# A change to a kernel

A Trainium2 kernel in raw Bass. Each change is traced through the code before it is run; then its result is given, and at the end why.

## The inputs

The reference program's inputs, by name, type and shape:

~~~text
x: float32 [4, 1024, 1024]
ctx_512: float32 [4, 1024, 256]
L0_xattn_W_k: float32 [256, 256]
L0_xattn_b_k: float32 [256]
L0_xattn_ln_gamma: float32 [1024]
L0_xattn_ln_beta: float32 [1024]
L0_ffn_gate_w: float32 [1024, 8]
L0_ffn_w1: float32 [8, 1024, 3584]
L0_ffn_w2: float32 [8, 3584, 1024]
L0_ffn_w3: float32 [8, 1024, 3584]
~~~

## The kernel

This version passes the check below. Parts that the changes do not touch are left out, as marked.

~~~python
import concourse.bass as bass
from concourse import mybir
from contextlib import ExitStack
F32 = mybir.dt.float32
F32R = mybir.dt.float32r
I32 = mybir.dt.int32
U32 = mybir.dt.uint32
ALU = mybir.AluOpType
ACT = mybir.ActivationFunctionType
AX = mybir.AxisListType
P = 128
BATCH, SEQ, D = 4, 1024, 1024
CD = 256
E, M = 8, 3584
T = BATCH * SEQ
KT = D // P
MT = M // P
BANK = 512
UNIT = 4
UNITS = SEQ // (UNIT * P)
BT = SEQ // P
LIST = T
NOROW = T
SB = 3
PADROW = E * LIST
TAB = E * LIST + 4 * P
SLOTS = (2 * T // P + E + 2 * E) // SB
META = 32
assert SLOTS < META
LN_EPS, SIM_EPS = 1e-5, 1e-6
SIM_SCALE = 1024 ** -0.5
class Chain:
    def __init__(self, eng, sem, base, per_pass):
        self.eng, self.sem, self.base, self.n, self.per_pass = eng, sem, base, 0, per_pass
    def __call__(self, ins):
        self.n += 1
        ins.then_inc(self.sem, 1)
        self.eng.wait_ge(self.sem, self.base + self.n)
    def close(self):
        assert self.n == self.per_pass, (self.n, self.per_pass)
def attend_and_route(nc, x, ctx_in, W_k, b_k, gamma, beta, gate_w, x1_out, x2_rows, table, meta):
    RING_PRE = 2
    RING_B = 12 + UNITS * 18
    with ExitStack() as st:
        def sb(name, shape, dt=F32):
            return st.enter_context(nc.sbuf_tensor(name, shape, dt))
        def sem(name):
            return st.enter_context(nc.semaphore(name))
        xin = sb("xin", [P, UNITS, UNIT, D])
        ctxt = sb("ctxt", [P, BT, CD])
        wk_in = sb("wk_in", [P, 2, CD])
        wkT = sb("wkT", [P, 2, CD])
        bk_row = sb("bk_row", [1, CD])
        ones_row = sb("ones_row", [1, BANK])
        gam = sb("gam", [P, D])
        bet = sb("bet", [P, D])
# ... lines 57 to 59 left out
        before = sb("before", [P, P])
        ctxT = sb("ctxT", [P, 2, SEQ])
        kvT = sb("kvT", [P, 2, SEQ])
        kv = sb("kv", [P, BT, CD])
        pn = sb("pn", [P, 2, D])
        pT = sb("pT", [P, KT, UNIT * P])
        oT = sb("oT", [P, 2, UNIT * P])
        z = sb("z", [P, 2, D])
        x1 = sb("x1", [P, 2, D])
        x2 = sb("x2", [P, 2, D])
        x2T = sb("x2T", [P, 2, KT, P])
        st_a = sb("st_a", [P, UNIT, 2, 6])
        mv_a = sb("mv_a", [P, UNIT, 2])
        rs_a = sb("rs_a", [P, UNIT])
        st_s = sb("st_s", [P, 2, 2, 6])
        mv_s = sb("mv_s", [P, 2, 2])
        rs_s = sb("rs_s", [P, 2])
        st_b = sb("st_b", [P, 2, 2, 6])
        mv_b = sb("mv_b", [P, 2, 2])
        rs_b = sb("rs_b", [P, 2])
# ... lines 80 to 86 left out
        lg = sb("lg", [P, BT, E])
        pr = sb("pr", [P, BT, E])
        t0 = sb("t0", [P, BT, E])
        oh1 = sb("oh1", [P, BT, E])
        oh2 = sb("oh2", [P, BT, E])
        both = sb("both", [P, BT, E])
        m1 = sb("m1", [P, BT])
        m2 = sb("m2", [P, BT])
        mk = sb("mk", [P, BT])
        msum = sb("msum", [P, BT])
        posf = sb("posf", [P, 2, BT])
        posi = sb("posi", [P, 2, BT], I32)
        rec = sb("rec", [P, 2, BT, 2], I32)
        rowid = sb("rowid", [P, BT], I32)
        pref = sb("pref", [P, E], I32)
        preff = sb("preff", [P, E])
        eidf = sb("eidf", [P, E])
        ebase = sb("ebase", [P, E])
        lbase = sb("lbase", [P, E])
        empty = sb("empty", [P, TAB // P, 2], I32)
        zrow = sb("zrow", [1, D])
        c8 = sb("c8", [P, 12, E])
        i8 = sb("i8", [P, 2, E], I32)
        sidx = sb("sidx", [1, META, E], I32)
        sl = sb("sl", [1, 8, META, E])
        metaf = sb("metaf", [1, 4, META])
        ring = st.enter_context(nc.psum_tensor("ring", [P, 2, BANK], F32))
        simp = st.enter_context(nc.psum_tensor("simp", [P, 2, D], F32))
        rout = st.enter_context(nc.psum_tensor("rout", [P, BANK], F32))
        lgp = rout[:, 0:BT * E].rearrange("p (t e) -> p t e", e=E)
        rkp = rout[:, BT * E:2 * BT * E].rearrange("p (t e) -> p t e", e=E)
        totp = rout[:, 2 * BT * E:2 * BT * E + E]
        s_const = sem("s_const")
        s_pool = sem("s_pool")
        s_mask = sem("s_mask")
        s_init = sem("s_init")
        s_ctx = sem("s_ctx")
        s_xin = [sem(f"s_xin{i}") for i in range(UNITS)]
        s_ring = sem("s_ring")
        s_ev = sem("s_ev")
# ... lines 127 to 132 left out
        s_z1 = sem("s_z1")
        s_nmx = sem("s_nmx")
        s_exp = sem("s_exp")
        s_x1 = sem("s_x1")
        s_mvb = sem("s_mvb")
        s_rsb = sem("s_rsb")
        s_x2 = sem("s_x2")
        s_st = [sem(f"s_st{i}") for i in range(2)]
        s_lg = sem("s_lg")
        s_lgr = sem("s_lgr")
        s_pe = sem("s_pe")
        s_both = sem("s_both")
        s_rk = sem("s_rk")
        s_rec = sem("s_rec")
        s_scat = sem("s_scat")
        s_dv = sem("s_dv")
        s_pq = sem("s_pq")
        xr = x.rearrange("b (t p) d -> (b t) p d", p=P)
        outr = x1_out.rearrange("b (t p) d -> (b t) p d", p=P)
        x2r = x2_rows[0:T, :].rearrange("(t p) d -> t p d", p=P)
        block = st.enter_context(nc.Block())
        @block.sync
        def _(sp):
            sp.dma_start(wk_in[:, :, :], W_k.rearrange("(a p) c -> p a c", p=P)).then_inc(s_const, 16)
            sp.dma_start(bk_row[:, :], b_k.rearrange("(a n) -> a n", a=1)).then_inc(s_const, 16)
            sp.dma_start(gam[:, :], gamma.partition_broadcast(P)).then_inc(s_const, 16)
            sp.dma_start(bet[:, :], beta.partition_broadcast(P)).then_inc(s_const, 16)
            sp.dma_start(gw[:, :, :], gate_w.rearrange("(k p) e -> p k e", p=P)).then_inc(s_const, 16)
            with sp.Fori(0, BATCH) as b:
                sp.wait_ge(s_ev, b * RING_B)
                sp.dma_start(ctxt[:, :, :],
                             ctx_in[bass.ds(b, 1)].rearrange("b (t p) c -> p (b t) c", p=P)).then_inc(s_ctx, 16)
                for u in range(UNITS):
                    sp.wait_ge(s_x1, b * BT)
                    sp.dma_start(xin[:, u, :, :], xr[bass.ds(b * BT + u * UNIT, UNIT)].rearrange(
                        "t p d -> p t d")).then_inc(s_xin[u], 16)
                for t in range(BT):
                    sp.wait_ge(s_x1, b * BT + t + 1)
                    sp.dma_start(outr[bass.ds(b * BT + t, 1)].rearrange("t p d -> (t p) d"),
                                 x1[:, t % 2, :]).then_inc(s_st[t % 2], 16)
                    sp.wait_ge(s_x2, b * BT + t + 1)
                    sp.dma_start(x2r[bass.ds(b * BT + t, 1)].rearrange("t p d -> (t p) d"),
                                 x2[:, t % 2, :]).then_inc(s_st[t % 2], 16)
            for i in range(2):
                sp.wait_ge(s_st[i], BATCH * BT // 2 * 32)
        @block.gpsimd
        def _(pool):
            step = Chain(pool, s_pool, 0, 13)
            nc.gpsimd.memset(leps[:, :], LN_EPS).then_inc(s_mask, 1)
            nc.gpsimd.memset(seps[:, :], SIM_EPS / SIM_SCALE ** 2).then_inc(s_mask, 1)
            nc.gpsimd.memset(onesm[:, :], 1.0).then_inc(s_mask, 1)
            nc.gpsimd.memset(zrow[:, :], 0.0).then_inc(s_mask, 1)
            nc.gpsimd.memset(ones_row[:, :], 1.0).then_inc(s_mask, 1)
            nc.gpsimd.memset(mhalf[:, :], -0.5).then_inc(s_mask, 1)
            step(nc.gpsimd.memset(ident[:, :], 1.0))
            step(nc.gpsimd.affine_select(out=ident[:, :], in_=ident[:, :], compare_op=ALU.is_equal, fill=0.0,
                                         base=0, pattern=[[1, P]], channel_multiplier=-1))
            step(nc.gpsimd.memset(before[:, :], 1.0))
            step(nc.gpsimd.affine_select(out=before[:, :], in_=before[:, :], compare_op=ALU.is_gt, fill=0.0,
                                         base=0, pattern=[[1, P]], channel_multiplier=-1))
            step(nc.gpsimd.iota(pref[:, :], [[-1, E]], base=E, channel_multiplier=0))
            step(nc.gpsimd.tensor_copy(preff[:, :], pref[:, :]))
            step(nc.gpsimd.tensor_scalar(eidf[:, :], preff[:, :], -1.0, float(E), ALU.mult, ALU.add))
            step(nc.gpsimd.tensor_scalar(ebase[:, :], eidf[:, :], float(LIST), None, ALU.mult))
            step(nc.gpsimd.tensor_copy(lbase[:, :], ebase[:, :]))
            step(nc.gpsimd.iota(rowid[:, :], [[P, BT]], base=0, channel_multiplier=1))
            step(nc.gpsimd.iota(sidx[:, :, :], [[1, META], [0, E]], base=0, channel_multiplier=0))
            step(nc.gpsimd.iota(empty[:, :, 0:1], [[0, TAB // P], [0, 1]], base=NOROW, channel_multiplier=0))
            step(nc.gpsimd.iota(empty[:, :, 1:2], [[0, TAB // P], [0, 1]], base=0, channel_multiplier=0))
            step.close()
            pool.dma_start(table.rearrange("(p n) c -> p (n c)", p=P),
                           empty[:, :, :].rearrange("p n c -> p (n c)")).then_inc(s_init, 16)
            pool.wait_ge(s_mask, 6)
            pool.dma_start(x2_rows[T:T + 1, :], zrow[:, :]).then_inc(s_init, 16)
            pool.wait_ge(s_init, 32)
            with pool.Fori(0, BATCH) as b:
                step = Chain(pool, s_pq, b * (UNITS * (1 + UNIT * 2)), UNITS * (1 + UNIT * 2))
                def sim_rstd(t):
                    pool.wait_ge(s_mvs, b * BT + t + 1)
                    step(nc.gpsimd.tensor_tensor(ve[:, 4 + t % 2:5 + t % 2], mv_s[:, t % 2, 1:2], seps[:, :],
                                                 ALU.add))
                    nc.gpsimd.tensor_tensor(rs_s[:, t % 2:t % 2 + 1], ve[:, 4 + t % 2:5 + t % 2], mhalf[:, 0:1],
                                            ALU.pow).then_inc(s_rss, 1)
                def row_rstd(t):
                    pool.wait_ge(s_mvb, b * BT + t + 1)
                    step(nc.gpsimd.tensor_tensor(ve[:, 8 + t % 2:9 + t % 2], mv_b[:, t % 2, 1:2], leps[:, 0:1],
                                                 ALU.add))
                    nc.gpsimd.tensor_tensor(rs_b[:, t % 2:t % 2 + 1], ve[:, 8 + t % 2:9 + t % 2], mhalf[:, 0:1],
                                            ALU.pow).then_inc(s_rsb, 1)
                for u in range(UNITS):
                    pool.wait_ge(s_mva, b * UNITS + u + 1)
                    step(nc.gpsimd.tensor_tensor(ve[:, 0:UNIT], mv_a[:, :, 1], leps[:, :], ALU.add))
                    nc.gpsimd.tensor_tensor(rs_a[:, :], ve[:, 0:UNIT], mhalf[:, :], ALU.pow).then_inc(s_rsa, 1)
                    for what, t in SCHEDULE:
                        if what == "stats":
                            sim_rstd(u * UNIT + t)
                        elif what == "x1":
                            row_rstd(u * UNIT + t)
                step.close()
                pool.wait_ge(s_rec, b + 1)
                pool.wait_ge(s_init, 32)
                for c in range(2):
                    for t in range(BT):
                        pool.indirect_dma_start(
                            out=table, out_offset=bass.IndirectOffsetOnAxis(ap=posi[:, c, t:t + 1], axis=0),
                            in_=rec[:, c, t, :], in_offset=None).then_inc(s_scat, 16)
            pool.wait_ge(s_scat, BATCH * 2 * BT * 16)
        @block.tensor
        def _(pe):
            pe.wait_ge(s_pool, 2)
            pe.wait_ge(s_mask, 6)
            pe.wait_ge(s_const, 80)
            for dc in range(2):
                for c in range(2):
                    mm = pe.transpose(ring[:, dc, c * P:(c + 1) * P], wk_in[:, dc, c * P:(c + 1) * P], ident[:, :])
                mm.then_inc(s_ring, 1)
            with pe.Fori(0, BATCH) as b:
# ... lines 250 to 260 left out
                for dc in range(2):
                    for jh in range(2):
                        pe.wait_ge(s_ev, g0 + max(n - 1, 4))
                        o = ring[:, n % 2, :]
                        for c in range(2):
                            pe.matmul(o, wkT[:, c, dc * P:(dc + 1) * P], ctxT[:, c, jh * BANK:(jh + 1) * BANK],
                                      start=(c == 0), stop=False)
                        pe.matmul(o, bk_row[:, dc * P:(dc + 1) * P], ones_row[:, :], start=False,
                                  stop=True).then_inc(s_ring, 1)
                        n += 1
                for q in range(BT // 2):
# ... lines 272 to 279 left out
                    n += 1
                for u in range(UNITS):
                    for t in range(UNIT):
                        pe.wait_ge(s_pn, b * BT + u * UNIT + t + 1)
# ... lines 284 to 300 left out
                    def sim(t):
                        pe.wait_ge(s_z1, b * BT + t - 1 if t >= 2 else b * BT)
                        for h in range(2):
                            for dc in range(2):
                                mm = pe.matmul(simp[:, t % 2, h * BANK:(h + 1) * BANK],
                                               oT[:, dc, (t % UNIT) * P:(t % UNIT + 1) * P],
                                               kvT[:, dc, h * BANK:(h + 1) * BANK], start=(dc == 0), stop=(dc == 1))
                        mm.then_inc(s_sim, 1)
                    sim(u * UNIT)
# ... lines 310 to 339 left out
        def _(act):
            def put(out, in_):
                nc.scalar.activation(out, in_, ACT.Copy).then_inc(s_ev, 1)
            for dc in range(2):
                act.wait_ge(s_ring, dc + 1)
                put(wkT[:, :, dc * P:(dc + 1) * P], ring[:, dc, 0:2 * P].rearrange("p (c j) -> p c j", c=2))
            with act.Fori(0, BATCH) as b:
                g0 = b * RING_B + RING_PRE
                n = 0
                for c in range(2):
                    for jh in range(2):
                        act.wait_ge(s_ring, g0 + n + 1)
                        put(ctxT[:, c, jh * BANK:(jh + 1) * BANK], ring[:, n % 2, :])
                        n += 1
                for dc in range(2):
                    for jh in range(2):
                        act.wait_ge(s_ring, g0 + n + 1)
                        put(kvT[:, dc, jh * BANK:(jh + 1) * BANK], ring[:, n % 2, :])
                        n += 1
                for q in range(BT // 2):
                    act.wait_ge(s_ring, g0 + n + 1)
                    put(kv[:, 2 * q:2 * q + 2, :], ring[:, n % 2, :].rearrange("p (h c) -> p h c", h=2))
                    n += 1
                for u in range(UNITS):
                    for t in range(UNIT):
                        for h in range(2):
                            act.wait_ge(s_ring, g0 + n + 1)
                            put(pT[:, 4 * h:4 * h + 4, t * P:(t + 1) * P],
                                ring[:, n % 2, :].rearrange("p (k i) -> p k i", k=4))
                            n += 1
                    for dc in range(2):
                        act.wait_ge(s_ring, g0 + n + 1)
                        put(oT[:, dc, :], ring[:, n % 2, :])
                        n += 1
                    for what, t in SCHEDULE:
                        t += u * UNIT
                        if what == "scores":
                            act.wait_ge(s_nmx, b * BT + t + 1)
                            nc.scalar.activation(z[:, t % 2, :], z[:, t % 2, :], ACT.Exp, bias=nmx[:, t % 2:t % 2 + 1],
                                                 accum_out=esum[:, t % 2:t % 2 + 1]).then_inc(s_exp, 1)
                        elif what == "x2":
                            for h in range(2):
                                act.wait_ge(s_ring, g0 + n + 1)
                                put(x2T[:, t % 2, 4 * h:4 * h + 4, :],
                                    ring[:, n % 2, :].rearrange("p (k i) -> p k i", k=4))
                                n += 1
                act.wait_ge(s_lgr, b + 1)
                nc.scalar.activation(pr[:, :, :], lg[:, :, :], ACT.Exp).then_inc(s_pe, 1)
        @block.vector
        def _(dve):
            V = nc.vector
            def loaded():
                dve.wait_ge(s_const, 80)
            dve.wait_ge(s_pool, 13)
            dve.wait_ge(s_const, 80)
            with dve.Fori(0, BATCH) as b:
                step = Chain(dve, s_dv, b * DV_STEPS, DV_STEPS)
                def stats(t):
                    dve.wait_ge(s_sim, b * BT + t + 1)
                    V.bn_stats(st_s[:, t % 2, 0, :], simp[:, t % 2, 0:BANK])
                    step(V.bn_stats(st_s[:, t % 2, 1, :], simp[:, t % 2, BANK:D]))
                    loaded()
                    V.bn_aggr(mv_s[:, t % 2, :], st_s[:, t % 2, :, :].rearrange("p a s -> p (a s)")
                              ).then_inc(s_mvs, 1)
                def scores(t):
                    dve.wait_ge(s_mvs, b * BT + t + 1)
                    zt = z[:, t % 2, :]
                    V.scalar_tensor_tensor(out=zt, in0=simp[:, t % 2, :], scalar=mv_s[:, t % 2, 0:1], in1=gam[:, :],
                                           op0=ALU.subtract, op1=ALU.mult).then_inc(s_z1, 1)
                    dve.wait_ge(s_rss, b * BT + t + 1)
                    dve.wait_ge(s_z1, b * BT + t + 1)
                    step(V.scalar_tensor_tensor(out=zt, in0=zt, scalar=rs_s[:, t % 2:t % 2 + 1], in1=bet[:, :],
                                                op0=ALU.mult, op1=ALU.add))
                    V.tensor_reduce(nmx[:, t % 2:t % 2 + 1], zt, AX.X, ALU.max, negate=True).then_inc(s_nmx, 1)
                def x1_tile(u, t):
                    g = u * UNIT + t
                    dve.wait_ge(s_exp, b * BT + g + 1)
                    step(V.reciprocal(rsum[:, g % 2:g % 2 + 1], esum[:, g % 2:g % 2 + 1]))
                    if g >= 2:
                        dve.wait_ge(s_st[g % 2], b * (BT // 2 * 32) + 32 * (g // 2))
                    else:
                        dve.wait_ge(s_st[g % 2], b * (BT // 2 * 32))
                    V.scalar_tensor_tensor(out=x1[:, g % 2, :], in0=z[:, g % 2, :], scalar=rsum[:, g % 2:g % 2 + 1],
                                           in1=xin[:, u, t, :], op0=ALU.mult, op1=ALU.add).then_inc(s_x1, 1)
                    dve.wait_ge(s_x1, b * BT + g + 1)
                    V.bn_stats(st_b[:, g % 2, 0, :], x1[:, g % 2, 0:BANK])
                    step(V.bn_stats(st_b[:, g % 2, 1, :], x1[:, g % 2, BANK:D]))
                    loaded()
                    V.bn_aggr(mv_b[:, g % 2, :], st_b[:, g % 2, :, :].rearrange("p a s -> p (a s)")
                              ).then_inc(s_mvb, 1)
                def x2_tile(g):
                    dve.wait_ge(s_mvb, b * BT + g + 1)
                    dve.wait_ge(s_rsb, b * BT + g + 1)
                    dve.wait_ge(s_lg, b * BT + max(g - 1, 0))
                    V.tensor_scalar(x2[:, g % 2, :], x1[:, g % 2, :], mv_b[:, g % 2, 0:1], rs_b[:, g % 2:g % 2 + 1],
                                    ALU.subtract, ALU.mult).then_inc(s_x2, 1)
                for u in range(UNITS):
                    dve.wait_ge(s_xin[u], b * 16 + 16)
                    for t in range(UNIT):
                        V.bn_stats(st_a[:, t, 0, :], xin[:, u, t, 0:BANK])
                        last = V.bn_stats(st_a[:, t, 1, :], xin[:, u, t, BANK:D])
                    step(last)
                    loaded()
                    for t in range(UNIT):
                        last = V.bn_aggr(mv_a[:, t, :], st_a[:, t, :, :].rearrange("p a s -> p (a s)"))
                    last.then_inc(s_mva, 1)
                    dve.wait_ge(s_mva, b * UNITS + u + 1)
                    dve.wait_ge(s_rsa, b * UNITS + u + 1)
                    for t in range(UNIT):
                        g = 12 + u * 18 + 2 * t - 4 + RING_PRE
                        if t >= 2:
                            dve.wait_ge(s_ring, b * RING_B + g + 2)
                        elif u == 1:
                            dve.wait_ge(s_ring, b * RING_B + 12 + 8 + RING_PRE)
                        else:
                            dve.wait_ge(s_ring, b * RING_B)
                        V.tensor_scalar(pn[:, t % 2, :], xin[:, u, t, :], mv_a[:, t, 0:1], rs_a[:, t:t + 1],
                                        ALU.subtract, ALU.mult).then_inc(s_pn, 1)
                    for what, t in SCHEDULE:
                        if what == "stats":
                            stats(u * UNIT + t)
                        elif what == "scores":
                            scores(u * UNIT + t)
                        elif what == "x1":
                            x1_tile(u, t)
                        else:
                            x2_tile(u * UNIT + t)
                def wide(a):
                    return a.unsqueeze(2).to_broadcast([P, BT, E])
                def pref_b():
                    return preff[:, :].unsqueeze(1).to_broadcast([P, BT, E])
# ... lines 471 to 473 left out
                dve.wait_ge(s_pe, b + 1)
                step(V.tensor_reduce(msum[:, :], pr[:, :, :], AX.X, ALU.add))
                step(V.reciprocal(m2[:, :], msum[:, :]))
                step(V.tensor_tensor(pr[:, :, :], pr[:, :, :], wide(m2[:, :]), ALU.mult))
                def choose(top, onehot):
                    step(V.tensor_reduce(top, pr[:, :, :], AX.X, ALU.max))
                    step(V.tensor_tensor(t0[:, :, :], pr[:, :, :], wide(top), ALU.is_equal))
                    step(V.tensor_tensor(t0[:, :, :], t0[:, :, :], pref_b(), ALU.mult))
                    step(V.tensor_reduce(mk[:, :], t0[:, :, :], AX.X, ALU.max))
                    step(V.tensor_tensor(onehot, t0[:, :, :], wide(mk[:, :]), ALU.is_equal))
                choose(m1[:, :], oh1[:, :, :])
                step(V.scalar_tensor_tensor(out=pr[:, :, :], in0=oh1[:, :, :], scalar=-2.0, in1=pr[:, :, :],
                                            op0=ALU.mult, op1=ALU.add))
                choose(m2[:, :], oh2[:, :, :])
                V.tensor_tensor(both[:, :, :], oh1[:, :, :], oh2[:, :, :], ALU.add).then_inc(s_both, 1)
                step(V.tensor_tensor(msum[:, :], m1[:, :], m2[:, :], ALU.add))
                step(V.reciprocal(mk[:, :], msum[:, :]))
                dve.wait_ge(s_scat, b * (2 * BT * 16))
                for c, top in enumerate((m1, m2)):
                    V.tensor_tensor(rec[:, c, :, 1].bitcast(F32), top[:, :], mk[:, :], ALU.mult)
                    step(V.tensor_copy(rec[:, c, :, 0], rowid[:, :]))
                dve.wait_ge(s_rk, b + 1)
                step(V.tensor_tensor(t0[:, :, :], rkp, lbase[:, :].unsqueeze(1).to_broadcast([P, BT, E]), ALU.add))
                for c, oh in enumerate((oh1, oh2)):
                    step(V.tensor_tensor(oh[:, :, :], oh[:, :, :], t0[:, :, :], ALU.mult))
                    step(V.tensor_reduce(posf[:, c, :], oh[:, :, :], AX.X, ALU.add))
                step(V.tensor_tensor(lbase[:, :], lbase[:, :], totp, ALU.add))
                step(V.tensor_scalar(rowid[:, :], rowid[:, :], float(SEQ), None, ALU.add))
                V.tensor_copy(posi[:, :, :], posf[:, :, :]).then_inc(s_rec, 1)
                step.close()
            step = Chain(dve, s_dv, BATCH * DV_STEPS, 38)
            cnt, has, blk, nsl, two, end, beg, th = (c8[:, i, :] for i in range(8))
            tmp, tm2 = c8[:, 8, :], c8[:, 9, :]
            step(V.tensor_tensor(cnt, lbase[:, :], ebase[:, :], ALU.subtract))
            step(V.tensor_scalar(has, cnt, 1.0, None, ALU.min))
            step(V.tensor_scalar(i8[:, 0, :], cnt, float(P - 1), None, ALU.add))
            step(V.tensor_scalar(i8[:, 1, :], i8[:, 0, :], 7, None, ALU.logical_shift_right))
            step(V.tensor_copy(tmp, i8[:, 1, :]))
            step(V.tensor_scalar(tmp, tmp, 2.0, None, ALU.max))
            step(V.tensor_tensor(blk, tmp, has, ALU.mult))
            step(V.tensor_scalar(i8[:, 0, :], blk, 2.0, 86.0, ALU.add, ALU.mult))
            step(V.tensor_scalar(i8[:, 1, :], i8[:, 0, :], 8, None, ALU.logical_shift_right))
            step(V.tensor_copy(nsl, i8[:, 1, :]))
            step(V.scalar_tensor_tensor(out=two, in0=nsl, scalar=3.0, in1=blk, op0=ALU.mult, op1=ALU.subtract))
            step(V.tensor_tensor(th, nsl, two, ALU.subtract))
            step(V.tensor_copy(tmp, nsl))
            step(V.tensor_copy(tm2[:, 0:1], tmp[:, 0:1]))
            step(V.tensor_tensor(tm2[:, 1:E], tmp[:, 1:E], tmp[:, 0:E - 1], ALU.add))
            step(V.tensor_copy(tmp[:, 0:2], tm2[:, 0:2]))
            step(V.tensor_tensor(tmp[:, 2:E], tm2[:, 2:E], tm2[:, 0:E - 2], ALU.add))
            step(V.tensor_copy(end[:, 0:4], tmp[:, 0:4]))
            step(V.tensor_tensor(end[:, 4:E], tmp[:, 4:E], tmp[:, 0:E - 4], ALU.add))
            step(V.tensor_tensor(beg, end, nsl, ALU.subtract))
            def by_slot(a):
                return a[0:1, :].unsqueeze(1).to_broadcast([1, META, E])
# ... lines 529 to 534 left out
            step(V.tensor_tensor(over, i_in, by_slot(th), ALU.subtract))
            step(V.tensor_scalar(t_a, over, 0.0, float(-P), ALU.max, ALU.mult))
            step(V.scalar_tensor_tensor(out=t_a, in0=i_in, scalar=float(SB * P), in1=t_a, op0=ALU.mult, op1=ALU.add))
            step(V.tensor_tensor(t_a, t_a, by_slot(ebase[:, :]), ALU.add))
            step(V.tensor_tensor(t_a, t_a, mine, ALU.mult))
            step(V.tensor_reduce(metaf[:, 1, :], t_a, AX.X, ALU.add))
            step(V.tensor_scalar(t_b, over, 0.0, None, ALU.is_ge))
            step(V.tensor_scalar(t_b, t_b, -1.0, float(SB), ALU.mult, ALU.add))
            step(V.tensor_tensor(t_b, t_b, mine, ALU.mult))
            step(V.tensor_reduce(metaf[:, 3, :], t_b, AX.X, ALU.add))
            step(V.tensor_tensor(t_a, mine, by_slot(eidf[:, :]), ALU.mult))
            step(V.tensor_reduce(metaf[:, 0, :], t_a, AX.X, ALU.add))
            is3, pl = sl[:, 6, :, 0], sl[:, 7, :, 0]
            V.tensor_scalar(is3, metaf[:, 3, :], float(SB), None, ALU.is_equal)
            step(V.tensor_scalar(pl, metaf[:, 1, :], float(2 * P - PADROW), None, ALU.add))
            V.tensor_tensor(pl, pl, is3, ALU.mult).then_inc(s_dv, 1)
            dve.wait_ge(s_dv, BATCH * DV_STEPS + 39)
            V.tensor_scalar(metaf[:, 2, :], pl, float(PADROW), None, ALU.add).then_inc(s_dv, 1)
            dve.wait_ge(s_dv, BATCH * DV_STEPS + 40)
            V.tensor_copy(meta[:, :, :], metaf[:, :, :]).then_inc(s_dv, 1)
            step.close()
SCHEDULE = [("stats", 0), ("stats", 1), ("scores", 0), ("scores", 1), ("x1", 0), ("stats", 2), ("x2", 0),
            ("scores", 2), ("x1", 1), ("stats", 3), ("x2", 1), ("scores", 3), ("x1", 2), ("x2", 2), ("x1", 3),
            ("x2", 3)]
DV_STEPS = UNITS * (1 + UNIT * 4) + 1 + 3 + 5 + 1 + 5 + 2 + 2 + 1 + 4 + 2
def experts(nc, w1, w3, w2, out, x2_rows, table, meta):
    STEP4 = MT // 4 - 1
    with ExitStack() as st:
        def sb(name, shape, dt=F32):
            return st.enter_context(nc.sbuf_tensor(name, shape, dt))
        def sem(name):
            return st.enter_context(nc.semaphore(name))
        raw13 = [sb(f"raw13_{i}", [P, 2, KT, 2 * P]) for i in range(2)]
        raw2 = [sb(f"raw2_{i}", [P, 2, D]) for i in range(2)]
        hi13 = [sb(f"hi13_{i}", [P, 2, KT, P], F32R) for i in range(2)]
        lo13 = [sb(f"lo13_{i}", [P, 2, KT, P], F32R) for i in range(2)]
        hi2 = [sb(f"hi2_{i}", [P, D], F32R) for i in range(2)]
        lo2 = [sb(f"lo2_{i}", [P, D], F32R) for i in range(2)]
        xg = sb("xg", [P, SB, D])
        xhi = sb("xhi", [P, KT, SB * P], F32R)
        xlo = sb("xlo", [P, KT, SB * P], F32R)
        sil = sb("sil", [P, SB * P])
        hid = sb("hid", [P, SB * P])
        hhi = [sb(f"hhi_{i}", [P, SB * P], F32R) for i in range(2)]
        hlo = [sb(f"hlo_{i}", [P, SB * P], F32R) for i in range(2)]
        y = sb("y", [P, SB, D])
        id_g = sb("id_g", [P, SB, 2], I32)
        id_s = sb("id_s", [P, SB, 2], I32)
        ident = sb("ident2", [P, P])
        p1 = st.enter_context(nc.psum_tensor("p1", [P, BANK], F32))
        p3 = st.enter_context(nc.psum_tensor("p3", [P, BANK], F32))
        acc = st.enter_context(nc.psum_tensor("acc", [P, SB, D], F32))
        s_raw13 = [sem(f"s_raw13_{i}") for i in range(2)]
        s_raw2 = [sem(f"s_raw2_{i}") for i in range(2)]
        s_hi13 = sem("s_hi13")
        s_lo13 = sem("s_lo13")
        s_hi2 = sem("s_hi2")
        s_lo2 = sem("s_lo2")
        s_h1 = sem("s_h1")
        s_h3 = sem("s_h3")
        s_sil = sem("s_sil")
        s_hid = sem("s_hid")
        s_hhi = sem("s_hhi")
        s_hlo = sem("s_hlo")
        s_out = sem("s_out")
        s_t = sem("s_t")
        s_thi = sem("s_thi")
        s_tlo = sem("s_tlo")
        s_ya = sem("s_ya")
        s_yd = sem("s_yd")
        s_idg = sem("s_idg")
        s_ids = sem("s_ids")
        s_xg = sem("s_xg")
        s_sc = sem("s_sc")
        s_id = sem("s_id")
        out_rows = out.rearrange("b s d -> (b s) d")
        w1v = w1.rearrange("e (k p) m -> e p k m", p=P)
        w3v = w3.rearrange("e (k p) m -> e p k m", p=P)
        w2v = w2.rearrange("e (m p) d -> e p m d", p=P)
        block = st.enter_context(nc.Block())
        def slot_value(eng, row, s, most):
            return eng.value_load(meta[0:1, row, bass.ds(s, 1)], min_val=0, max_val=most)
        @block.sync
        def _(sp):
            def load(e, pair, parity, s):
                if not (isinstance(pair, int) and pair == 0 and isinstance(s, int)):
                    sp.wait_ge(s_lo13, s * MT + pair * 2 - 2)
                sp.dma_start(raw13[parity][:, 0], w1v[bass.ds(e, 1), :, :, bass.ds(pair * 2 * P, 2 * P)].rearrange(
                    "e p k m -> (e p) k m")).then_inc(s_raw13[parity], 16)
                sp.dma_start(raw13[parity][:, 1], w3v[bass.ds(e, 1), :, :, bass.ds(pair * 2 * P, 2 * P)].rearrange(
                    "e p k m -> (e p) k m")).then_inc(s_raw13[parity], 16)
                if not (isinstance(pair, int) and pair == 0 and isinstance(s, int)):
                    sp.wait_ge(s_lo2, s * MT + pair * 2 - 2)
                sp.dma_start(raw2[parity][:, :, :], w2v[bass.ds(e, 1), :, bass.ds(pair * 2, 2), :].rearrange(
                    "e p m d -> (e p) m d")).then_inc(s_raw2[parity], 16)
            e0 = slot_value(sp, 0, 0, E - 1)
            load(e0, 0, 0, 0)
            with sp.Fori(0, SLOTS) as s:
                nb = slot_value(sp, 3, s, SB)
                with sp.If(nb >= 2):
                    e = slot_value(sp, 0, s, E - 1)
                    with sp.Fori(0, MT // 4 - 1) as i:
                        load(e, i * 2 + 1, 1, s)
                        load(e, i * 2 + 2, 0, s)
                    load(e, MT // 2 - 1, 1, s)
                nxt = slot_value(sp, 3, s + 1, SB)
                with sp.If(nxt >= 2):
                    e = slot_value(sp, 0, s + 1, E - 1)
                    load(e, 0, 0, s + 1)
        @block.scalar
        def _(act):
            def split13(s, fills, par4):
                j, half = par4 // 2, par4 % 2
                act.wait_ge(s_raw13[j], (s * (MT // 4) + fills) * 32)
                nc.scalar.activation(hi13[par4 % 2][:, :, :, :].rearrange("p a k c -> p (a k) c"),
                                     raw13[j][:, :, :, half * P:(half + 1) * P].rearrange("p a k c -> p (a k) c"),
                                     ACT.Copy).then_inc(s_hi13, 1)
            def tile(s, base, q, quad, last):
                g = s * MT + base
                if not last:
                    act.wait_ge(s_h3, g + q)
                    split13(s, quad + (1 if q == 3 else 0), (q + 1) % 4)
                act.wait_ge(s_h1, g + q + 1)
                act.wait_ge(s_hid, g + q)
                nc.scalar.activation(sil[:, :], p1[:, 0:SB * P], ACT.Silu).then_inc(s_sil, 1)
                act.wait_ge(s_raw2[q // 2], (s * (MT // 4) + quad) * 16)
                nc.scalar.activation(hi2[q % 2][:, :], raw2[q // 2][:, q % 2, :], ACT.Copy).then_inc(s_hi2, 1)
                act.wait_ge(s_hid, g + q + 1)
                nc.scalar.activation(hhi[q % 2][:, :], hid[:, :], ACT.Copy).then_inc(s_hhi, 1)
            def rows_split(n):
                for q in range(2 * SB):
                    blk, k = q // 2, 4 * (q % 2)
                    act.wait_ge(s_t, n * (2 * SB) + q + 1)
                    nc.scalar.activation(xhi[:, k:k + 4, blk * P:(blk + 1) * P],
                                         (p1, p3)[q % 2][:, :].rearrange("p (k i) -> p k i", k=4),
                                         ACT.Copy).then_inc(s_thi, 1)
            rows_split(0)
            split13(0, 1, 0)
            with act.Fori(0, SLOTS) as s:
                nb = slot_value(act, 3, s, SB)
                nxt = slot_value(act, 3, s + 1, SB)
                with act.If(nb >= 2):
                    with act.Fori(0, STEP4) as i:
                        for q in range(4):
                            tile(s, i * 4, q, i + 1, False)
                    for q in range(4):
                        tile(s, STEP4 * 4, q, STEP4 + 1, q == 3)
                    rows_split(s + 1)
                with act.If(nxt >= 2):
                    split13(s + 1, 1, 0)
                with act.If(nb >= 2):
                    act.wait_ge(s_ids, s * 32 + 32)
                    act.wait_ge(s_out, s + 1)
                    act.wait_ge(s_sc, s * (SB * 16))
                    for j in range(SB):
                        last = nc.scalar.activation(y[:, j, 0:BANK], acc[:, j, 0:BANK], ACT.Copy,
                                                    scale=id_s[:, j, 1:2].bitcast(F32))
                    last.then_inc(s_ya, 1)
        @block.vector
        def _(dve):
            V = nc.vector
            def split13(s, m, par4):
                j, half = par4 // 2, par4 % 2
                g = s * MT + m
                dve.wait_ge(s_hi13, g + 1)
                V.tensor_tensor(lo13[par4 % 2][:, :, :, :].rearrange("p a k c -> p (a k) c"),
                                raw13[j][:, :, :, half * P:(half + 1) * P].rearrange("p a k c -> p (a k) c"),
                                hi13[par4 % 2][:, :, :, :].rearrange("p a k c -> p (a k) c").bitcast(F32),
                                ALU.subtract).then_inc(s_lo13, 1)
            def tile(s, base, q, last):
                g = s * MT + base
                if not last:
                    split13(s, base + (q + 1), (q + 1) % 4)
                dve.wait_ge(s_h3, g + q + 1)
                dve.wait_ge(s_sil, g + q + 1)
                dve.wait_ge(s_hlo, g + q)
                V.tensor_tensor(hid[:, :], sil[:, :], p3[:, 0:SB * P], ALU.mult).then_inc(s_hid, 1)
                dve.wait_ge(s_hi2, g + q + 1)
                V.tensor_tensor(lo2[q % 2][:, :], raw2[q // 2][:, q % 2, :], hi2[q % 2][:, :].bitcast(F32),
                                ALU.subtract).then_inc(s_lo2, 1)
                dve.wait_ge(s_hhi, g + q + 1)
                V.tensor_tensor(hlo[q % 2][:, :], hid[:, :], hhi[q % 2][:, :].bitcast(F32),
                                ALU.subtract).then_inc(s_hlo, 1)
            def rows_split(n):
                for q in range(2 * SB):
                    blk, k = q // 2, 4 * (q % 2)
                    dve.wait_ge(s_thi, n * (2 * SB) + q + 1)
                    V.tensor_tensor(xlo[:, k:k + 4, blk * P:(blk + 1) * P],
                                    (p1, p3)[q % 2][:, :].rearrange("p (k i) -> p k i", k=4),
                                    xhi[:, k:k + 4, blk * P:(blk + 1) * P].bitcast(F32),
                                    ALU.subtract).then_inc(s_tlo, 1)
            rows_split(0)
            split13(0, 0, 0)
            with dve.Fori(0, SLOTS) as s:
                nb = slot_value(dve, 3, s, SB)
                nxt = slot_value(dve, 3, s + 1, SB)
                with dve.If(nb >= 2):
                    with dve.Fori(0, STEP4) as i:
                        for q in range(4):
                            tile(s, i * 4, q, False)
                    for q in range(4):
                        tile(s, STEP4 * 4, q, q == 3)
                    rows_split(s + 1)
                with dve.If(nxt >= 2):
                    split13(s + 1, 0, 0)
                with dve.If(nb >= 2):
                    dve.wait_ge(s_ids, s * 32 + 32)
                    dve.wait_ge(s_out, s + 1)
                    dve.wait_ge(s_sc, s * (SB * 16))
                    for j in range(SB):
                        last = V.tensor_scalar(y[:, j, BANK:D], acc[:, j, BANK:D], id_s[:, j, 1:2].bitcast(F32), None,
                                               ALU.mult)
                    last.then_inc(s_yd, 1)
        @block.tensor
        def _(pe):
            def hidden(s, m, par, nb, after_rows):
# ... lines 751 to 757 left out
                for a, (bank, done) in enumerate(((p1, s_h1), (p3, s_h3))):
# ... lines 759 to 765 left out
                    mm.then_inc(done, 1)
            def down(s, m, par, nb, first, last, blocks=None):
                g = s * MT + m
                pe.wait_ge(s_hlo, g + 1)
                pe.wait_ge(s_lo2, g + 1)
                for j in blocks if blocks is not None else range(nb):
                    for h in range(2):
                        o = acc[:, j, h * BANK:(h + 1) * BANK]
                        rows, cols = slice(j * P, (j + 1) * P), slice(h * BANK, (h + 1) * BANK)
                        pe.matmul(o, hhi[par][:, rows], hi2[par][:, cols], start=first, stop=False)
                        pe.matmul(o, hhi[par][:, rows], lo2[par][:, cols], start=False, stop=False)
                        mm = pe.matmul(o, hlo[par][:, rows], hi2[par][:, cols], start=False, stop=last)
                return mm
            def turn(n, q, first=False):
                blk, k = q // 2, 4 * (q % 2)
                if q == 0:
                    pe.wait_ge(s_xg, n * (SB * 16) + SB * 16)
                if q >= 2:
                    pe.wait_ge(s_tlo, n * (2 * SB) + q - 1)
                elif not first:
                    pe.wait_ge((s_sil, s_hid)[q], n * MT)
                for j in range(4):
                    mm = pe.transpose((p1, p3)[q % 2][:, j * P:(j + 1) * P], xg[:, blk, (k + j) * P:(k + j + 1) * P],
                                      ident[:, :])
                mm.then_inc(s_t, 1)
            def slot(s, nb):
# ... lines 792 to 808 left out
                turn(s + 1, 5)
            pe.wait_ge(s_id, 2)
            for h in range(2):
                for c in range(4):
                    pe.transpose(acc[:, SB - 1, h * BANK + c * P:h * BANK + (c + 1) * P], ident[:, :], ident[:, :])
            for q in range(2 * SB):
                turn(0, q, first=True)
            with pe.Fori(0, SLOTS) as s:
# ... lines 817 to 819 left out
                with pe.If(nb == 2):
                    slot(s, 2)
        @block.gpsimd
        def _(pool):
            pool.memset(ident[:, :], 1.0).then_inc(s_id, 1)
            pool.wait_ge(s_id, 1)
            nc.gpsimd.affine_select(out=ident[:, :], in_=ident[:, :], compare_op=ALU.is_equal, fill=0.0,
                                    base=0, pattern=[[1, P]], channel_multiplier=-1).then_inc(s_id, 1)
            def records(s, to, done):
                place = slot_value(pool, 1, s, E * LIST)
                third = slot_value(pool, 2, s, E * LIST)
                pool.dma_start(to[:, 0:2, :], table[bass.ds(place, 2 * P), :].rearrange("(j p) c -> p j c", p=P)
                               ).then_inc(done, 16)
                pool.dma_start(to[:, 2, :], table[bass.ds(third, P), :]).then_inc(done, 16)
            def gather(n):
                records(n, id_g, s_idg)
                pool.wait_ge(s_idg, n * 32 + 32)
                pool.wait_ge(s_id, 2)
                for j in range(SB):
                    pool.indirect_dma_start(out=xg[:, j, :], out_offset=None, in_=x2_rows,
                                            in_offset=bass.IndirectOffsetOnAxis(ap=id_g[:, j, 0:1], axis=0)
                                            ).then_inc(s_xg, 16)
            gather(0)
            with pool.Fori(0, SLOTS) as s:
                nb = slot_value(pool, 3, s, SB)
                with pool.If(nb >= 2):
                    pool.wait_ge(s_t, s * (2 * SB) + 2 * SB)
                    pool.wait_ge(s_xg, s * (SB * 16) + SB * 16)
                    gather(s + 1)
                    records(s, id_s, s_ids)
                    pool.wait_ge(s_ids, s * 32 + 32)
                    pool.wait_ge(s_ya, s + 1)
                    pool.wait_ge(s_yd, s + 1)
                    for j in range(SB):
                        pool.wait_ge(s_id, 2)
                        pool.indirect_dma_start(
                            out=out_rows, out_offset=bass.IndirectOffsetOnAxis(ap=id_s[:, j, 0:1], axis=0),
                            in_=y[:, j, :], in_offset=None, compute_op=ALU.add, bounds_check=T - 1,
                            oob_is_err=False).then_inc(s_sc, 16)
                        pool.wait_ge(s_sc, s * (SB * 16) + (j + 1) * 16)
def moe_kernel(nc, x, ctx_in, W_k, b_k, gamma, beta, gate_w, w1, w2, w3, out):
    x2_rows = nc.dram_tensor("x2_rows", [T + 1, D], F32, kind="Internal").ap()
    table = nc.dram_tensor("table", [TAB, 2], I32, kind="Internal").ap()
    with nc.sbuf_tensor("meta", [1, 4, META], I32) as meta:
        attend_and_route(nc, x, ctx_in, W_k, b_k, gamma, beta, gate_w, out, x2_rows, table, meta)
        experts(nc, w1, w3, w2, out, x2_rows, table, meta)
_INS = ['x', 'ctx_512', 'L0_xattn_W_k', 'L0_xattn_b_k', 'L0_xattn_ln_gamma', 'L0_xattn_ln_beta', 'L0_ffn_gate_w',
        'L0_ffn_w1', 'L0_ffn_w2', 'L0_ffn_w3']
def kernel(**inputs):
    import numpy as _np
    import concourse.bacc as _bacc
    from concourse.bass_utils import run_bass_kernel_spmd as _run
    nc = _bacc.Bacc("TRN2", target_bir_lowering=False, num_devices=1)
    arrays, args = {}, []
    for name in _INS:
        a = _np.ascontiguousarray(inputs[name])
        arrays[f"in_{name}"] = a
        args.append(nc.dram_tensor(f"in_{name}", a.shape, mybir.dt.from_np(a.dtype), kind="ExternalInput").ap())
    args.append(nc.dram_tensor("out_x", (BATCH, SEQ, D), F32, kind="ExternalOutput").ap())
# ... lines 879 to 882 left out
~~~

## The check

Each version is built for the chip and then run in the instruction-level simulator with its race detector on. The run must end, and the outputs must be finite and agree with the reference within bounds. A version can fail by a data race, a semaphore race, a deadlock, NaN or inf, wrong values, a read of memory that it has not written, or a refusal by the build. The simulator fills memory that was never written with NaN and refuses most reads of bytes that still belong to an earlier tile.

## Change 1, to the kernel above

~~~diff
--- before.py
+++ after.py
@@ -98,6 +98,7 @@
         posi = sb("posi", [P, 2, BT], I32)
         rec = sb("rec", [P, 2, BT, 2], I32)
         rowid = sb("rowid", [P, BT], I32)
+        seqs = sb("seqs", [P, BT], I32)
         pref = sb("pref", [P, E], I32)
         preff = sb("preff", [P, E])
         eidf = sb("eidf", [P, E])
@@ -144,6 +145,7 @@
         s_both = sem("s_both")
         s_rk = sem("s_rk")
         s_rec = sem("s_rec")
+        s_row = sem("s_row")
         s_scat = sem("s_scat")
         s_dv = sem("s_dv")
         s_pq = sem("s_pq")
@@ -177,7 +179,7 @@
                 sp.wait_ge(s_st[i], BATCH * BT // 2 * 32)
         @block.gpsimd
         def _(pool):
-            step = Chain(pool, s_pool, 0, 13)
+            step = Chain(pool, s_pool, 0, 14)
             nc.gpsimd.memset(leps[:, :], LN_EPS).then_inc(s_mask, 1)
             nc.gpsimd.memset(seps[:, :], SIM_EPS / SIM_SCALE ** 2).then_inc(s_mask, 1)
             nc.gpsimd.memset(onesm[:, :], 1.0).then_inc(s_mask, 1)
@@ -196,6 +198,7 @@
             step(nc.gpsimd.tensor_scalar(ebase[:, :], eidf[:, :], float(LIST), None, ALU.mult))
             step(nc.gpsimd.tensor_copy(lbase[:, :], ebase[:, :]))
             step(nc.gpsimd.iota(rowid[:, :], [[P, BT]], base=0, channel_multiplier=1))
+            step(nc.gpsimd.iota(seqs[:, :], [[0, BT]], base=SEQ, channel_multiplier=0))
             step(nc.gpsimd.iota(sidx[:, :, :], [[1, META], [0, E]], base=0, channel_multiplier=0))
             step(nc.gpsimd.iota(empty[:, :, 0:1], [[0, TAB // P], [0, 1]], base=NOROW, channel_multiplier=0))
             step(nc.gpsimd.iota(empty[:, :, 1:2], [[0, TAB // P], [0, 1]], base=0, channel_multiplier=0))
@@ -230,7 +233,7 @@
                             row_rstd(u * UNIT + t)
                 step.close()
                 pool.wait_ge(s_rec, b + 1)
-                pool.wait_ge(s_init, 32)
+                nc.gpsimd.tensor_tensor(rowid[:, :], rowid[:, :], seqs[:, :], ALU.add).then_inc(s_row, 1)
                 for c in range(2):
                     for t in range(BT):
                         pool.indirect_dma_start(
@@ -388,17 +391,15 @@
         @block.vector
         def _(dve):
             V = nc.vector
-            def loaded():
-                dve.wait_ge(s_const, 80)
-            dve.wait_ge(s_pool, 13)
+            dve.wait_ge(s_pool, 14)
             dve.wait_ge(s_const, 80)
             with dve.Fori(0, BATCH) as b:
                 step = Chain(dve, s_dv, b * DV_STEPS, DV_STEPS)
                 def stats(t):
                     dve.wait_ge(s_sim, b * BT + t + 1)
                     V.bn_stats(st_s[:, t % 2, 0, :], simp[:, t % 2, 0:BANK])
-                    step(V.bn_stats(st_s[:, t % 2, 1, :], simp[:, t % 2, BANK:D]))
-                    loaded()
+                    V.bn_stats(st_s[:, t % 2, 1, :], simp[:, t % 2, BANK:D])
+                    dve.drain()
                     V.bn_aggr(mv_s[:, t % 2, :], st_s[:, t % 2, :, :].rearrange("p a s -> p (a s)")
                               ).then_inc(s_mvs, 1)
                 def scores(t):
@@ -423,8 +424,8 @@
                                            in1=xin[:, u, t, :], op0=ALU.mult, op1=ALU.add).then_inc(s_x1, 1)
                     dve.wait_ge(s_x1, b * BT + g + 1)
                     V.bn_stats(st_b[:, g % 2, 0, :], x1[:, g % 2, 0:BANK])
-                    step(V.bn_stats(st_b[:, g % 2, 1, :], x1[:, g % 2, BANK:D]))
-                    loaded()
+                    V.bn_stats(st_b[:, g % 2, 1, :], x1[:, g % 2, BANK:D])
+                    dve.drain()
                     V.bn_aggr(mv_b[:, g % 2, :], st_b[:, g % 2, :, :].rearrange("p a s -> p (a s)")
                               ).then_inc(s_mvb, 1)
                 def x2_tile(g):
@@ -437,9 +438,8 @@
                     dve.wait_ge(s_xin[u], b * 16 + 16)
                     for t in range(UNIT):
                         V.bn_stats(st_a[:, t, 0, :], xin[:, u, t, 0:BANK])
-                        last = V.bn_stats(st_a[:, t, 1, :], xin[:, u, t, BANK:D])
-                    step(last)
-                    loaded()
+                        V.bn_stats(st_a[:, t, 1, :], xin[:, u, t, BANK:D])
+                    dve.drain()
                     for t in range(UNIT):
                         last = V.bn_aggr(mv_a[:, t, :], st_a[:, t, :, :].rearrange("p a s -> p (a s)"))
                     last.then_inc(s_mva, 1)
@@ -489,6 +489,7 @@
                 step(V.tensor_tensor(msum[:, :], m1[:, :], m2[:, :], ALU.add))
                 step(V.reciprocal(mk[:, :], msum[:, :]))
                 dve.wait_ge(s_scat, b * (2 * BT * 16))
+                dve.wait_ge(s_row, b)
                 for c, top in enumerate((m1, m2)):
                     V.tensor_tensor(rec[:, c, :, 1].bitcast(F32), top[:, :], mk[:, :], ALU.mult)
                     step(V.tensor_copy(rec[:, c, :, 0], rowid[:, :]))
@@ -498,7 +499,6 @@
                     step(V.tensor_tensor(oh[:, :, :], oh[:, :, :], t0[:, :, :], ALU.mult))
                     step(V.tensor_reduce(posf[:, c, :], oh[:, :, :], AX.X, ALU.add))
                 step(V.tensor_tensor(lbase[:, :], lbase[:, :], totp, ALU.add))
-                step(V.tensor_scalar(rowid[:, :], rowid[:, :], float(SEQ), None, ALU.add))
                 V.tensor_copy(posi[:, :, :], posf[:, :, :]).then_inc(s_rec, 1)
                 step.close()
             step = Chain(dve, s_dv, BATCH * DV_STEPS, 38)
@@ -556,7 +556,7 @@
 SCHEDULE = [("stats", 0), ("stats", 1), ("scores", 0), ("scores", 1), ("x1", 0), ("stats", 2), ("x2", 0),
             ("scores", 2), ("x1", 1), ("stats", 3), ("x2", 1), ("scores", 3), ("x1", 2), ("x2", 2), ("x1", 3),
             ("x2", 3)]
-DV_STEPS = UNITS * (1 + UNIT * 4) + 1 + 3 + 5 + 1 + 5 + 2 + 2 + 1 + 4 + 2
+DV_STEPS = 2 * BT + 1 + 3 + 5 + 1 + 5 + 2 + 2 + 1 + 4 + 1
 def experts(nc, w1, w3, w2, out, x2_rows, table, meta):
     STEP4 = MT // 4 - 1
     with ExitStack() as st:
@@ -581,6 +581,7 @@
         id_g = sb("id_g", [P, SB, 2], I32)
         id_s = sb("id_s", [P, SB, 2], I32)
         ident = sb("ident2", [P, P])
+        ticks = sb("ticks", [P, 2])
         p1 = st.enter_context(nc.psum_tensor("p1", [P, BANK], F32))
         p3 = st.enter_context(nc.psum_tensor("p3", [P, BANK], F32))
         acc = st.enter_context(nc.psum_tensor("acc", [P, SB, D], F32))
@@ -607,6 +608,7 @@
         s_xg = sem("s_xg")
         s_sc = sem("s_sc")
         s_id = sem("s_id")
+        s_tick = sem("s_tick")
         out_rows = out.rearrange("b s d -> (b s) d")
         w1v = w1.rearrange("e (k p) m -> e p k m", p=P)
         w3v = w3.rearrange("e (k p) m -> e p k m", p=P)
@@ -831,14 +833,18 @@
                 pool.dma_start(to[:, 0:2, :], table[bass.ds(place, 2 * P), :].rearrange("(j p) c -> p j c", p=P)
                                ).then_inc(done, 16)
                 pool.dma_start(to[:, 2, :], table[bass.ds(third, P), :]).then_inc(done, 16)
+            def tick(n):
+                pool.wait_ge(s_tick, n + 1)
+                nc.gpsimd.tensor_tensor(ticks[:, 0:1], ticks[:, 0:1], ticks[:, 1:2], ALU.add).then_inc(s_tick, 1)
             def gather(n):
                 records(n, id_g, s_idg)
                 pool.wait_ge(s_idg, n * 32 + 32)
-                pool.wait_ge(s_id, 2)
+                tick(n * 2)
                 for j in range(SB):
                     pool.indirect_dma_start(out=xg[:, j, :], out_offset=None, in_=x2_rows,
                                             in_offset=bass.IndirectOffsetOnAxis(ap=id_g[:, j, 0:1], axis=0)
                                             ).then_inc(s_xg, 16)
+            nc.gpsimd.memset(ticks[:, :], 0.0).then_inc(s_tick, 1)
             gather(0)
             with pool.Fori(0, SLOTS) as s:
                 nb = slot_value(pool, 3, s, SB)
@@ -850,13 +856,13 @@
                     pool.wait_ge(s_ids, s * 32 + 32)
                     pool.wait_ge(s_ya, s + 1)
                     pool.wait_ge(s_yd, s + 1)
+                    tick(s * 2 + 3 - 2)
                     for j in range(SB):
-                        pool.wait_ge(s_id, 2)
                         pool.indirect_dma_start(
                             out=out_rows, out_offset=bass.IndirectOffsetOnAxis(ap=id_s[:, j, 0:1], axis=0),
                             in_=y[:, j, :], in_offset=None, compute_op=ALU.add, bounds_check=T - 1,
                             oob_is_err=False).then_inc(s_sc, 16)
-                        pool.wait_ge(s_sc, s * (SB * 16) + (j + 1) * 16)
+                    pool.wait_ge(s_sc, s * (SB * 16) + SB * 16)
 def moe_kernel(nc, x, ctx_in, W_k, b_k, gamma, beta, gate_w, w1, w2, w3, out):
     x2_rows = nc.dram_tensor("x2_rows", [T + 1, D], F32, kind="Internal").ap()
     table = nc.dram_tensor("table", [TAB, 2], I32, kind="Internal").ap()
~~~

### Trace

1. Hunks in order.
- `seqs` [P, BT] int32 is added, 32 bytes per partition.
- `s_row` is added.
- The pool's setup chain goes from 13 to 14 steps.
- An iota fills `seqs` with SEQ.
- In the pool's batch loop, `wait_ge(s_init, 32)` goes and a Pool add on `rowid` with `s_row` comes in.
- On DVE, `loaded()` goes, the `s_pool` wait becomes 14, and three counted waits (stats, x1, unit statistics) become `dve.drain()`.
- DVE waits `s_row` >= b before reading `rowid`, and its own `rowid` add goes.
- `DV_STEPS` changes.
- In `experts`, `ticks` [P, 2] (8 bytes) and `s_tick` are added.
- `tick(n)` replaces the `s_id` wait in `gather`, a memset seeds `ticks`, `tick(s * 2 + 3 - 2)` precedes the scatters, and the scatter wait moves outside the j loop.

2. Setup chain. The printed steps are: ident 2, before 2, pref, preff, eidf, ebase, lbase, rowid, seqs, sidx, and empty twice. That is 14, so `step.close()` holds, and DVE's `wait_ge(s_pool, 14)` is met only after all of them. PE waits `s_pool` >= 2, still the two ident steps. `seqs` is written whole before its only reader, the Pool add, because each step waits on its own increment.

3. Is the Pool add legal and exact? Both inputs and the output are int32 in SBUF. GPSIMD may use SBUF, and the Trainium skill's GPSIMD page says an all-int32 add there is exact. The result is therefore rowid + 1024, as before.

4. `rowid` ordering. DVE at b=0 waits `s_row` >= 0 and reads the iota values through `step(V.tensor_copy(rec[:, c, :, 0], rowid[:, :]))`, each copy waited. It later posts `s_rec` = 1. Pool waits `s_rec` >= 1 and adds, and `s_row` becomes 1. At b=1 DVE waits `s_row` >= 1, and at b=3 it waits 3, met after the third add. Does the second add race the first on the Pool cores? It waits `s_rec` >= 2, which DVE posts only after `s_row` >= 1, and each core touches its own partitions. Ordered. The scatters read `posi` and `rec`, not `rowid`.

5. The removed `s_init` wait inside the loop repeats `pool.wait_ge(s_init, 32)` before the loop, and nothing raises `s_init` later. Nothing is lost there.

6. `s_dv` count. Per tile, `scores` has one step and `x1_tile` has one (the reciprocal), giving 2*BT = 16. The tail has one in the left-out lines (the term `+ 1`, unchanged), then 3, 5, 1, 5, 2, 2, 1, 4, and now only `lbase`, so 1. This matches the new `DV_STEPS`. The final chain's base is `BATCH * DV_STEPS`, so its 38, 39 and 40 shift consistently.

7. Do the drains order the statistics? In `stats`, two bn_stats write `st_s[:, t % 2]`, then a drain, then bn_aggr reads it. The skill's PSUM page says a drain waits for the engine to go fully idle, so both writes are complete. The same applies to `st_b` and to the eight `st_a` writes.

8. Reuse of those buffers. `st_s` slot 0 is rewritten by stats 2, after scores 0 waited `s_mvs`. `st_b` slot 0 is rewritten at g=2, after x2 0 waited `s_mvb`. `st_a` at u=1 follows the `s_mva` wait of u=0. `mv_s` slot 0 is rewritten after the `s_z1` wait in scores 0 and after Pool's `s_rss`. `mv_b` slot 0 at g=2 follows `s_st[0]` >= 32, whose x2 store came after `s_x2`. All closed by semaphores that remain.

9. The `loaded()` waits repeated `wait_ge(s_const, 80)`, which stands before the loop. They carried no other ordering.

10. `experts`, first trip of the new counter. `nc.gpsimd.memset(ticks[:, :], 0.0).then_inc(s_tick, 1)` gives 1. `gather(0)` calls `tick(0)`: `pool.wait_ge(s_tick, 1)` passes, the add reads memset bytes, and `s_tick` becomes 2.

11. Loop trip s=0. Is the If taken? `metaf` row 3 is `mine` times (SB minus 0 or 1), so a used slot holds 2 or 3. With 8192 choices made, some expert has rows, and every such expert has `blk` of at least 2 and a slot. Slots are laid out from `beg`, so slot 0 is in use (`mine` itself is in left-out lines). The body is entered.

12. In that body Pool waits `s_t` >= 6, which the six prologue turns supply, and `s_xg` >= 48, which gather(0) supplies. It then runs `gather(s + 1)`, that is gather(1). Its records arrive, `s_idg` reaches 64, and `tick(n * 2)` = `tick(2)` executes `pool.wait_ge(s_tick, 3)`. The value is 2. Which instruction could add the third? The only increments are the memset, done, and the add inside `tick`. The other call, `tick(s * 2 + 3 - 2)` = `tick(1)`, waits for 2 and would raise the count to 3, but it stands below `gather(s + 1)` on the same Pool stream. The wait for 3 is ahead of the only instruction that could satisfy it.

13. The order might have worked with the numbers swapped: gather(s+1) needs 2s+2, while the code asks for 2s+3; the scatter call comes second and asks for 2s+2. The thresholds are in the opposite order to the program. No other engine names `s_tick`, so Pool stops at s=0. PE's `turn(1, 0)` waits `s_xg` >= 96 and never gets it. ACT and DVE stop in their `rows_split(1)`.

14. Remaining places. The `s_id` waits dropped from Pool guard no Pool reader of `ident`; PE keeps `pe.wait_ge(s_id, 2)`. The three scatter-adds now overlap in flight, which would need unique real rows between them; they lie behind the stuck wait and are never issued. The added 32 and 8 bytes are small.

15. Weighing. The routing part holds up: the riskiest new access there is the Pool write of `rowid`, closed by `dve.wait_ge(s_row, b)` and `s_rec`. The expert part has a wait for `s_tick` >= 3 with only 2 increments ahead of it, on every schedule and in the first slot. The overlapped scatters come later and are only possible trouble. The forecast is a hang in the first expert slot.

Verdict before the run: it deadlocks (chance of passing: 2 in 100).

### Result

The version deadlocked.

~~~text
DeadlockException: Deadlock detected!
simulate(): machine quiescent with 8 timeline(s) still parked — deadlock:
  Core 0: PL waits for an instruction of its own.
  The program has branches, so an instruction said to be still to come may never run.
  Core 0: PL is stuck at I-3385 (TensorTensor, kernel.py:838): s_tick (Sem159) is 2 and must be >= 3. PL I-3385 (TensorTensor, kernel.py:838) would add 1, but PL is stuck at it; 1 more instruction would add to it.
  Core 0: PE is stuck at I-2831 (RegisterAlu, just before kernel.py:790): s_xg (Sem156) is 48 and must be >= 96. PL I-3388 (DMACopy, kernel.py:844) would add 16, but comes 2 instructions after I-3385, where PL is stuck; 2 more instructions would add to it.
  Core 0: DVE is stuck at I-2404 (TensorTensor, kernel.py:724): s_thi (Sem150) is 6 and must be >= 7. ACT I-2152 (Activation, kernel.py:670) would add 1, but ACT is stuck at it; 5 more instructions would add to it.
  Core 0: SP is stuck at I-3510 (FusedRegOps, just before kernel.py:624): s_lo13 (Sem139) is 28 and must be >= 30. DVE I-2278 (TensorTensor, kernel.py:702) adds 1 on each pass of its loop, and DVE is stuck in that loop at I-2404; 7 more instructions would add to it.
  Core 0: ACT is stuck at I-2152 (Activation, kernel.py:670): s_t (Sem149) is 6 and must be >= 7. PE I-2836 (Matmult, kernel.py:790) would add 1, but comes 4 instructions after I-2831, where PE is stuck; 11 more instructions would add to it.
~~~

## Trying a fix

Steps 12 and 13 found it: Pool's TensorTensor at I-3385 is `tick(2)`, with `s_tick` at 2 against 3. A repair must number the calls in program order: 1, then 2s+2 in `gather(s + 1)`, then 2s+3 before the scatters.

~~~diff
--- before.py
+++ after.py
@@ -837,8 +837,8 @@
                 pool.wait_ge(s_tick, n + 1)
                 nc.gpsimd.tensor_tensor(ticks[:, 0:1], ticks[:, 0:1], ticks[:, 1:2], ALU.add).then_inc(s_tick, 1)
-            def gather(n):
+            def gather(n, seen):
                 records(n, id_g, s_idg)
                 pool.wait_ge(s_idg, n * 32 + 32)
-                tick(n * 2)
+                tick(seen)
                 for j in range(SB):
                     pool.indirect_dma_start(out=xg[:, j, :], out_offset=None, in_=x2_rows,
@@ -846,5 +846,5 @@
                                             ).then_inc(s_xg, 16)
             nc.gpsimd.memset(ticks[:, :], 0.0).then_inc(s_tick, 1)
-            gather(0)
+            gather(0, 0)
             with pool.Fori(0, SLOTS) as s:
                 nb = slot_value(pool, 3, s, SB)
@@ -852,10 +852,10 @@
                     pool.wait_ge(s_t, s * (2 * SB) + 2 * SB)
                     pool.wait_ge(s_xg, s * (SB * 16) + SB * 16)
-                    gather(s + 1)
+                    gather(s + 1, s * 2 + 1)
                     records(s, id_s, s_ids)
                     pool.wait_ge(s_ids, s * 32 + 32)
                     pool.wait_ge(s_ya, s + 1)
                     pool.wait_ge(s_yd, s + 1)
-                    tick(s * 2 + 3 - 2)
+                    tick(s * 2 + 2)
                     for j in range(SB):
                         pool.indirect_dma_start(
~~~

The counter goes 1, 2 after `gather(0, 0)`, then 2s+3 and 2s+4 in slot s, so every wait equals what Pool has already issued. The risk is what the hang hid: three accumulating scatters now overlap. An expert lists a token once and padding names row T, which the bounds check drops, so their rows should be distinct. The unordered `table` scatters already pass. A pass is likely. Chance of passing: 77 in 100.

The patched version passed the check.

The run confirms that the patched counts let every wait be met, and the check finds no race in the overlapped scatters; a chip was not run. The patch cures the fault and gives up no overlap or line of purpose. The try's "A repair must number the calls" is too strong: moving the scatter's `tick` above `gather(s + 1)`, with the failing version's numbers, also fits the count.

## Why change 1 failed

The deciding rule comes from the code and the message: a wait cannot be met by an increment that stands behind it on its own stream. Before the change Pool waited there for `s_id` >= 2, a fixed count that its own setup had already supplied, so no slot's order mattered. A chip would hang too (not run); the Trainium skill's page "Debugging Trainium Hangs" lists unsatisfiable semaphore waits as a usual cause.

The trace in hindsight. Step 12 decided it, and step 13 gave the general form that the patch matches. Step 6 took one chain step and step 11 took `mine` from left-out lines; the message confirms that the slot body was entered.

The patched version also clears, as far as the check goes, the doubts about the drains, the `rowid` handover and the `s_dv` count. The possible trouble of step 14, three scatter-adds in flight together, is still in the patched version and raised nothing there. That their rows are distinct rests partly on `rkp`, which is computed in left-out lines.

To carry over. When an engine waits for a counting semaphore that only its own instructions raise, write down the count before each wait in program order, for the prologue, the first loop trip and trip s in general. No threshold may exceed that count.
